# A change to a kernel

A Trainium2 kernel in raw Bass. Each change is traced through the code before it is run; then its result is given, and at the end why.

## The inputs

From the reference program:

~~~python
kernel_name = 'mk_gnn_resnorm_d4_gnn_r64_9af2a5'
~~~

The reference program's inputs, by name, type and shape:

~~~text
x: float32 [10000, 512]
src: int32 [2500]
dst: int32 [2500]
edge_attr_20: float32 [2500, 20]
edge_attr_4: float32 [2500, 4]
edge_attr_64: float32 [2500, 64]
edge_weight: float32 [2500]
L0_gnn_W1: float32 [1088, 512]
L0_gnn_b1: float32 [512]
L0_gnn_W2: float32 [512, 512]
L0_gnn_b2: float32 [512]
L0_gnn_W3: float32 [1024, 512]
L0_gnn_b3: float32 [512]
L0_gnn_W4: float32 [512, 512]
L0_gnn_b4: float32 [512]
L0_gnn_gamma: float32 [512]
L0_gnn_beta: float32 [512]
L1_gnn_W_l: float32 [512, 512]
L1_gnn_b_l: float32 [512]
L1_gnn_W_r: float32 [512, 512]
L1_gnn_gamma: float32 [512]
L1_gnn_beta: float32 [512]
L2_gnn_w_in2f_s: float32 [128, 32]
L2_gnn_w_in2f_v: float32 [128, 32]
L2_gnn_W1: float32 [20, 32]
L2_gnn_b1: float32 [32]
L2_gnn_W2: float32 [32, 192]
L2_gnn_b2: float32 [192]
L2_gnn_w_f2o1_s: float32 [64, 128]
L2_gnn_w_f2o1_v: float32 [64, 128]
L2_gnn_w_f2o2_s: float32 [128, 128]
L2_gnn_w_f2o2_v: float32 [128, 128]
L3_gnn_W: float32 [512, 1536]
~~~

## The kernel

This version passes the check below. Parts that the changes do not touch are left out, as marked.

~~~python
from contextlib import ExitStack, contextmanager
import numpy as np
import concourse.bass as bass
from concourse import mybir
F32 = mybir.dt.float32
I32 = mybir.dt.int32
ALU = mybir.AluOpType
ACT = mybir.ActivationFunctionType
AX_X = mybir.AxisListType.X
P = 128
N = 10000
D = 512
KB = D // P
E = 2500
EDGE_TILES = -(-E // P)
LAST_START = E - P
OVERLAP = (EDGE_TILES - 1) * P - LAST_START
ROWS = 10240
NODE_TILES = ROWS // P
USED_TILES = -(-N // P)
LAST_VALID_TILE = N // P
GROUP = 4
COUNT = 16
GROUPS = EDGE_TILES // GROUP
# ... lines 25 to 27 left out
HEADS = 8
HD = D // HEADS
ATT = D + HEADS
LN_EPS = 1e-5
# ... lines 32 to 38 stand in the diff
ACT_SET = "natural_log_exp_and_others"
MISH_ONE = 10.0
class Shared:
    pass
def at_rows(index_column):
    return bass.IndirectOffsetOnAxis(ap=index_column, axis=0)
def message_phase(nc, k):
    k.sum0 = nc.dram_tensor("sum0_counted", [ROWS, D + COUNT], F32).ap()
    with phase(nc, "m_") as (sb, ps, sem), ExitStack() as ctx:
# ... lines 48 to 51 left out
        bias = sb("bias", [P, 2, KB])
# ... lines 53 to 65 left out
        p_S = ps("p_S", [P, D])
        PARTS, FILLS = 4, 10
        COUNTS = (3, 3, 2, 2, 3, 3, 0, 0)
        row_i = sb("row_i", [P, E], I32)
        col_f = sb("col_f", [P, 2, EDGE_TILES])
        repeated, unique_f = sb("repeated", [P, 2, EDGE_TILES]), sb("unique_f", [P, 2, EDGE_TILES])
        counted = sb("counted", [P, E // PARTS])
# ... lines 73 to 79 left out
        y4, cut = sb("y4", [P, EDGE_TILES, 4]), sb("cut", [P, EDGE_TILES])
# ... lines 81 to 86 left out
        const_done, v, src_rows_used, unique_done = sem("const"), sem("setup_v"), sem("src_rows_used"), sem("unique")
# ... lines 88 to 93 left out
        c_done, c_out, s_done, s_out, scattered = (
            sem("c_done"), sem("c_out"), sem("s_done"), sem("s_out"), sem("scattered0"))
# ... lines 96 to 103 left out
        CHUNKS = len(chunk)
        STEPS = CHUNKS // GROUPS
# ... lines 106 to 109 left out
        def _(sp):
            sp.dma_start(k.index[:, 0, :], k.src_cols).then_inc(cols_in, 16)
            sp.dma_start(k.index[:, 1, :], k.dst_cols).then_inc(cols_in, 16)
# ... lines 113 to 340 left out
        def _(dve):
# ... lines 342 to 377 left out
            def count(n):
                t, part = n // PARTS, n % PARTS
# ... lines 380 to 460 left out
        def sem(name):
            sems.append(nc.alloc_semaphore(prefix + name))
            return sems[-1]
# ... lines 464 to 467 left out
def row_scale(pool, k, var, mean, tmp, rstd, shift, done, base, norms=1):
    factor, add = (1.0, LN_EPS) if norms == 1 else (1.0 + LN_EPS + LN_EPS ** 2, LN_EPS ** 3)
# ... lines 470 to 477 left out
def dense_phase(nc, k):
    k.p = nc.dram_tensor("p_rows", [ROWS + 16, D], F32).ap()
    k.state = nc.dram_tensor("state", [ROWS, STATE], F32).ap()
    k.update = nc.dram_tensor("update", [ROWS, D], F32).ap()
    with phase(nc, "d_") as (sb, ps, sem), ExitStack() as ctx:
# ... lines 483 to 488 left out
        stats, mv, small = two("stats", (P, 2, 6)), two("mv", (P, 2, 2)), two("small", (P, 2, 4))
# ... lines 490 to 498 left out
        o_done, xb_done, y_done, st_done, mv_done, sc_done, yn_done, xbeta_done, yg_done, zz_done = (
# ... lines 500 to 521 left out
        def rows(table, i):
# ... lines 523 to 607 left out
        def _(act):
# ... lines 609 to 620 left out
            def normalise_y(i, b):
# ... lines 622 to 624 left out
                nc.scalar.activation(yn[b][:, :], y[b][:, :], ACT.Identity, bias=small[b][:, 0, 2:3],
                                     scale=small[b][:, 0, 1:2]).then_inc(yn_done, 1)
            def u_turned_out(i, b):
# ... lines 628 to 630 left out
                nc.scalar.activation(uT[b][:, :, :], p_uT[:, :].rearrange("p (c n) -> p c n", c=KB), ACT.Copy,
                                     scale=-2.0).then_inc(uT_done, 1)
# ... lines 633 to 643 left out
            def normalise_x1(i, b):
# ... lines 645 to 648 left out
                nc.scalar.activation(x1[b][:, :], zz[b][:, :], ACT.Identity, bias=small[b][:, 1, 2:3],
                                     scale=small[b][:, 1, 1:2]).then_inc(x1_done, 1)
# ... lines 651 to 759 left out
def aggregate_phase(nc, k):
    with phase(nc, "a_") as (sb, ps, sem), ExitStack() as ctx:
        T, LINKS = EDGE_TILES, EDGE_TILES // 2
# ... lines 763 to 766 left out
        gamma, beta, bl, mean, var, tmp = (sb(n, [P, D])[:, :] for n in ("gamma", "beta", "bl", "mean", "var", "tmp"))
        rows_i = sb("rows_i", [P, E], I32)
        cross = sb("cross", [P, LINKS, P])
        SCRATCH = 5
        equal = k.dst_rows_sb[:, T - SCRATCH:T, :].rearrange("p t d -> p (t d)")
        col_f, one_f, out_f, seen, twin = (
            sb("col_f", [P, 2, T]), sb("one_f", [P, 2, T]), sb("out_f", [P, T]), sb("seen", [P, T]), sb("twin", [P, LINKS]))
# ... lines 774 to 857 left out
        def _(act):
# ... lines 859 to 880 left out
            nc.scalar.activation(tmp, mean, ACT.Square).then_inc(mean_sq, 1)
# ... lines 882 to 884 left out
            nc.scalar.activation(var, var, ACT.Exp, scale=-0.5).then_inc(dev_done, 1)
        @block.vector
        def _(dve):
# ... lines 888 to 895 left out
            def ready(ins):
                setup[0] += 1
                ins.then_inc(cols, 1)
                dve.wait_ge(cols, setup[0])
# ... lines 900 to 904 left out
            for g in range(LINKS):
                mask = nc.vector.tensor_scalar(cross[:, g, :], rows_i[:, 2 * g * P:(2 * g + 1) * P],
                                               col_f[:, 1, 2 * g + 1:2 * g + 2], None, ALU.is_equal)
                if g < LINKS - 1:
                    mask.then_inc(cross_done, 1)
            ready(mask)
            dve.sem_inc(dst_used, 1)
            ready(nc.vector.tensor_reduce(twin[:, :], cross[:, :, :], AX_X, ALU.max))
            nc.vector.memset(cross[0:OVERLAP, LINKS - 1, :], 0.0).then_inc(cross_done, 1)
            odd = lambda buf: buf.rearrange("p (g a) -> p g a", a=2)[:, :, 1:2]
            away = one_f[:, 1, :]
            wide = lambda col: col.rearrange("p (g a) -> p g a", a=1)
            ready(nc.vector.tensor_scalar(odd(out_f[:, :]), odd(away), float(N), None, ALU.is_ge))
            ready(nc.vector.tensor_tensor(wide(twin[:, :]), wide(twin[:, :]), odd(out_f[:, :]), ALU.max))
            ready(nc.vector.tensor_scalar(odd(out_f[:, :]), odd(col_f[:, 1, :]), other_row[:, 0:1], -1.0, ALU.subtract,
                                          ALU.mult))
            ready(nc.vector.tensor_tensor(odd(out_f[:, :]), odd(out_f[:, :]), wide(twin[:, :]), ALU.mult))
# ... lines 922 to 930 stand in the diff
            nc.vector.tensor_copy(k.unique[:, 1, :], out_f[:, :]).then_inc(firsts, 1)
            for t in range(T):
                dve.wait_ge(new_in[t % 4], 16 * (t // 4 + 1))
# ... lines 934 to 943 left out
            step(nc.vector.tensor_scalar(mean, p_sum[:, :], 1.0 / N, None, ALU.mult))
            dve.wait_ge(mean_sq, 1)
            step(nc.vector.scalar_tensor_tensor(out=var, in0=p_sq[:, :], scalar=1.0 / N, in1=tmp,
                                                op0=ALU.mult, op1=ALU.subtract))
            step(nc.vector.tensor_scalar(var, var, 0.0, LN_EPS, ALU.max, ALU.add))
# ... lines 949 to 954 left out
def tail_buffers(nc, k):
    k.tail = ExitStack()
    sb = lambda name, shape: k.tail.enter_context(nc.sbuf_tensor("pair_" + name, shape, F32, side="right"))
    sem = lambda name: k.tail.enter_context(nc.semaphore("pair_" + name))
# ... lines 959 to 961 left out
        some(ROW_BUFS, n, [P, 2]) for n in ("total", "neg", "ss", "rstd", "shift"))
# ... lines 963 to 965 left out
    k.pair_p_in, k.pair_gone, k.pair_filled, k.pair_added = (
        [sem(f"{n}{i}") for i in range(ROW_BUFS)] for n in ("p_in", "gone", "filled", "added"))
    k.quotient, k.quotient_steps, k.quotient_done = sb("quotient", [P, D]), sem("quotient_steps"), sem("quotient")
    k.pair_x1_in = [sem(f"x1_in{i}") for i in range(2)]
    k.pair_scaled, k.pair_shifted, k.pair_leaky, k.pair_y, k.pair_ready, k.tile_squared, k.tile_sc, k.tile_out = (
        sem(n) for n in ("scaled", "shifted", "leaky", "y", "ready", "squared", "sc", "out"))
# ... lines 972 to 976 left out
def reciprocal_deviation(nc, k, act, var, neg_mean, rstd, shift, done, base, norms=1, over=1):
    n = var.shape[-1]
    col = 0 if norms == 1 else 1
    nc.scalar.activation(rstd, var, ACT.Ln, bias=k.eps[:, col:col + 1], scale=norm_factors(norms)[0] / over
                         ).then_inc(done, 1)
    act.wait_ge(done, base + 1)
    nc.scalar.activation(rstd, rstd, ACT.Exp, scale=-0.5).then_inc(done, 1)
    act.wait_ge(done, base + 2)
    for i in range(n):
# ... lines 986 to 998 stand in the diff
    assert done == 2 * PAIRS
    return tiles
def rows_of_pair(table, j):
    return table[j * 2 * P:(j + 1) * 2 * P, :].rearrange("(p a) d -> p a d", a=2)
def pair_load_p(nc, k, sp, j):
    if j >= ROW_BUFS:
        sp.wait_ge(k.pair_gone[j % ROW_BUFS], 16 * (j // ROW_BUFS))
    sp.dma_start(k.pair_rows[j % ROW_BUFS][:, :, :], rows_of_pair(k.p, j)).then_inc(k.pair_p_in[j % ROW_BUFS], 16)
def filled_times(j):
# ... lines 1008 to 1017 stand in the diff
    b = j % ROW_BUFS
    pool.wait_ge(k.pair_filled[b], 16 * filled_times(j))
    nc.gpsimd.dma_start(k.pair_rows[b][:, :, :], rows_of_pair(k.p, j), accum_op=ALU.add).then_inc(k.pair_added[b], 16)
# ... lines 1021 to 1024 left out
def pair_store(nc, k, sp, j):
    sp.wait_ge(k.tile_out, 2 * (j + 1))
    sp.dma_start(rows_of_pair(k.out, j), k.pair_rows[j % ROW_BUFS][:, :, :]).then_inc(k.pair_gone[j % ROW_BUFS], 16)
def pair_leaky(nc, k, dve, j):
    b = j % ROW_BUFS
    a = k.pair_rows[b][:, :, :]
    wide = lambda row: row[:, :].rearrange("p (a d) -> p a d", a=1).to_broadcast([P, 2, D])
    if j < PLAIN:
# ... lines 1033 to 1035 left out
    nc.vector.tensor_tensor(a, a, wide(k.bn_scale), ALU.mult).then_inc(k.pair_scaled, 1)
    dve.wait_ge(k.pair_scaled, j + 1)
    if j < PLAIN:
        nc.vector.tensor_tensor(a, a, wide(k.bn_shift), ALU.add).then_inc(k.pair_shifted, 1)
# ... lines 1040 to 1042 left out
def pair_means(nc, k, dve, j):
# ... lines 1044 to 1046 left out
    for s in range(2):
        row = k.pair_rows[b][:, s, :]
        nc.vector.scalar_tensor_tensor(out=row, in0=k.pair_x1[j % 2][:, s, :], scalar=2.0, in1=row, op0=ALU.mult,
                                       op1=ALU.add, accum_out=k.pair_total[b][:, s:s + 1]).then_inc(k.pair_y, 1)
# ... lines 1051 to 1053 left out
def tile_normalise(nc, k, act, u):
    j, s = u // 2, u % 2
    b, one = j % ROW_BUFS, slice(s, s + 1)
    row, neg = k.pair_rows[b][:, s, :], k.pair_neg[b][:, one]
# ... lines 1058 to 1063 left out
    nc.scalar.activation(row, row, ACT.Identity, bias=k.pair_shift[b][:, one], scale=k.pair_rstd[b][:, one]
                         ).then_inc(k.tile_out, 1)
def edge_rows_phase(nc, k):
    tail_buffers(nc, k)
    with phase(nc, "e_") as (sb, ps, sem), ExitStack() as ctx:
        T = EDGE_TILES
# ... lines 1070 to 1073 left out
        total, neg, squares, rstd, shift = (
            [sb(f"{n}{i}", [P, 2]) for i in range(2)] for n in ("total", "neg", "squares", "rstd", "shift"))
        scratch = [sb(f"scratch{i}", [P, D]) for i in range(2)]
        edge, part, sumT = ([sb(f"{n}{i}", [P, w]) for i in range(2)]
                            for n, w in (("edge", 8 * F), ("part", 3 * F), ("sumT", 2 * P)))
        update = [sb(f"update{i}", [P, D]) for i in range(4)]
        o1v, o1vT, o2v = sb("o1v", [P, B]), sb("o1vT", [B, P]), sb("o2v", [B, B])
        w_s, w_low, w_high = (k.pair_scratch[:, i * B:(i + 1) * B] for i in range(3))
        p_T, p_F, p_S, p_U = ([ps(f"p_{n}{i}", [P, D]) for i in range(2)] for n in "TFSU")
        w_in = sem("w_in")
        other_in = [sem(f"other_in{i}") for i in range(4)]
        dst_scaled, src_scaled, shifted, leaky, y_done, ready, squared, sc, x2_done = (
            sem(n) for n in ("dst_scaled", "src_scaled", "shifted", "leaky", "y", "ready", "squared", "sc", "x2"))
        turned, turned_out, feat, s_part, v_part, dot, edge_done, s_done, s_out, u_done, u_out = (
            sem(n) for n in ("turned", "turned_out", "feat", "s_part", "v_part", "dot", "edge", "s_done", "s_out",
# ... lines 1089 to 1091 left out
        def rows_of(u):
            return (k.dst_rows_sb, k.src_rows_sb)[u % 2][:, u // 2, :]
# ... lines 1094 to 1097 left out
        def _(sp):
# ... lines 1099 to 1103 left out
            sp.dma_start(w_s[0:2 * F, :], k.L2_o1s).then_inc(w_in, 16)
            sp.dma_start(k.o2s[:, :], k.L2_o2s).then_inc(o1v_in, 16)
            for j in range(PLAIN):
# ... lines 1107 to 1113 stand in the diff
            def gather(u):
                if u >= 4:
                    if u % 2 == 0:
# ... lines 1117 to 1120 left out
                pool.indirect_dma_start(other[u % 4][:, :], None, table[:, :],
                                        at_rows(k.index[:, side, u // 2:u // 2 + 1])).then_inc(other_in[u % 4], 16)
            def scatter(t):
# ... lines 1124 to 1126 left out
                pool.indirect_dma_start(k.update[:, :], at_rows(k.unique[:, 0, t:t + 1]), update[t % 4][:, :], None,
                                        compute_op=ALU.add).then_inc(scattered, 16)
# ... lines 1129 to 1144 left out
        def _(dve):
            wide = lambda row: row[:, :].rearrange("p (a d) -> p a d", a=1).to_broadcast([P, 2, D])
            def norm(t):
# ... lines 1148 to 1157 left out
                nc.vector.tensor_tensor(a[b][:, :, :], a[b][:, :, :], wide(k.bn_shift), ALU.add).then_inc(shifted, 1)
# ... lines 1159 to 1172 left out
                nc.vector.tensor_scalar(neg[b][:, :], total[b][:, :], -1.0 / D, None, ALU.mult).then_inc(ready, 1)
            def message(t):
# ... lines 1175 to 1178 left out
                if t >= 2:
                    dve.wait_ge(s_done, t - 1)
# ... lines 1181 to 1191 left out
                nc.vector.tensor_reduce(e4[:, 0, 1, :], part[b][:, :].rearrange("p (c f) -> p f c", c=3), AX_X,
                                        ALU.add).then_inc(edge_done, 1)
# ... lines 1194 to 1201 left out
            scale, small, n = k.bn_scale[:, :], a[0][:, 0, :], 0
# ... lines 1203 to 1211 left out
        def _(act):
            def x2_rows(t):
# ... lines 1214 to 1222 left out
                for s in range(2):
                    nc.scalar.activation(rows_of(2 * t + s), y[b][:, s, :], ACT.Identity, bias=shift[b][:, s:s + 1],
                                         scale=rstd[b][:, s:s + 1]).then_inc(x2_done, 1)
# ... lines 1226 to 1258 left out
        def _(pe):
# ... lines 1260 to 1277 left out
            def tile_sums(t):
# ... lines 1279 to 1287 left out
                last.then_inc(s_done, 1)
# ... lines 1289 to 1319 left out
def values_phase(nc, k):
    with phase(nc, "f_") as (sb, ps, sem), ExitStack() as ctx:
        T, ROWS_AHEAD, STEPS = EDGE_TILES, 4, EDGE_TILES + 4
        y = [sb(f"y{i}", [P, 2, D]) for i in range(ROWS_AHEAD)]
        logs, pos = (sb(n, [P, 2, B]) for n in ("logs", "pos"))
        ssp, sspT = ([sb(f"{n}{i}", [P, 2, B]) for i in range(2)] for n in ("ssp", "sspT"))
        total, neg, squares, rstd, shift = (
            [sb(f"{n}{i}", [P, 2]) for i in range(2)] for n in ("total", "neg", "squares", "rstd", "shift"))
        scratch = sb("scratch", [P, D])
        slots = lambda first, n: k.same_dst[:, first:first + n, :].rearrange("p t e -> p (t e)")
        head_rows, prod, q = slots(0, 8).rearrange("p (h e) -> p h e", h=HEADS), slots(8, KB), slots(12, KB)
        srcT = k.same_dst[:, 16:20, :]
        dstT = [k.column_acc[:, i, :].rearrange("p (c e) -> p c e", c=KB) for i in range(2)]
        cand = k.filters[:, :, :, :].rearrange("p t c f -> p (t c f)")[:, KB * 2 * D:KB * 2 * D + HEADS * P].rearrange(
            "p (h e) -> p h e", h=HEADS)
        away, scoresT = sb("away", [P, P]), sb("scoresT", [HEADS, P])
# ... lines 1336 to 1342 stand in the diff
        rows_in = [sem(f"rows_in{i}") for i in range(ROWS_AHEAD)]
        turned, turned_out, logs_done, pos_done, ssp_done, ssp_turned, ssp_out, second_done, second_out, y_done = (
            sem(n) for n in ("turned", "turned_out", "logs", "pos", "ssp", "ssp_turned", "ssp_out", "second",
                             "second_out", "y"))
        ready, squared, sc, x3_done = (sem(n) for n in ("ready", "squared", "sc", "x3"))
        q_done, q_out, k_done, prod_done, aw_done, aw_turned, aw_out, spread_done, away_done, cand_done = (
# ... lines 1349 to 1367 stand in the diff
            return (k.src_rows_sb, k.dst_rows_sb)[s][:, t, :]
        def state_parts(buf):
            return buf[:, 0:ATT].rearrange("p (h f) -> p h f", h=HEADS)
        block = ctx.enter_context(nc.Block())
        @block.sync
        def _(sp):
            sp.dma_start(k.wqk, k.L3_W[:, 0:2 * D].rearrange("(c p) n -> p c n", p=P)).then_inc(k.wqk_in, 16)
            sp.dma_start(k.wv[:, :, :], k.L3_W[:, 2 * D:3 * D].rearrange("(c p) n -> p c n", p=P)).then_inc(k.wqk_in, 16)
            for j in range(PAIRS):
                if j + 2 < PAIRS:
                    pair_load_x1(nc, k, sp, j + 2)
                if j:
                    pair_store(nc, k, sp, j - 1)
# ... lines 1381 to 1388 stand in the diff
                if t >= ROWS_AHEAD:
                    pool.wait_ge(x3_done, 2 * (t - ROWS_AHEAD) + 2)
                for s in range(2):
                    pool.indirect_dma_start(y[t % ROWS_AHEAD][:, s, :], None, k.update[:, :],
                                            at_rows(k.index[:, s, t:t + 1])).then_inc(rows_in[t % ROWS_AHEAD], 16)
            def gather_state(t):
                if t:
                    pool.wait_ge(gone, 16 * t)
                pool.indirect_dma_start(old[t % 2][:, 0:STATE], None, k.state[:, :],
                                        at_rows(k.index[:, 0, t:t + 1])).then_inc(old_in, 16)
            def scatter_state(t):
# ... lines 1400 to 1405 stand in the diff
            nc.gpsimd.memset(head_rows[0:HEADS, :, :], 0.0).then_inc(heads_set, 1)
            pool.wait_ge(heads_set, 1)
            nc.gpsimd.affine_select(head_rows[0:HEADS, :, :], head_rows[0:HEADS, :, :], pattern=[[1, HEADS], [0, P]],
                                    base=0, channel_multiplier=-1, compare_op=ALU.not_equal, fill=1.0
                                    ).then_inc(heads_set, 1)
            given = HERE[0]
            for step in range(STEPS):
                t = step - 4
                if 0 <= t < T:
                    scatter_state(t)
                    if t + 1 < T:
                        gather_state(t + 1)
# ... lines 1418 to 1449 stand in the diff
                pe.wait_ge(x3_done, 2 * t + s + 1)
                if t:
# ... lines 1452 to 1473 left out
            def product(out, xT, w, done):
                for c in range(KB):
                    last = nc.tensor.matmul(out[:, :], xT[:, c, :], w[:, c, :], start=(c == 0), stop=(c == KB - 1))
                last.then_inc(done, 1)
            def queries(t):
                pe.wait_ge(turned_out, 2 * t + 1)
                if t:
                    pe.wait_ge(vw_done, t - 1)
                    pe.wait_ge(q_out, t)
                product(p_qv, srcT, k.wqk[:, :, 0:D], q_done)
# ... lines 1484 to 1488 left out
            def turn_scores(t):
                pe.wait_ge(aw_done, t + 1)
                nc.tensor.transpose(p_k[0:HEADS, 0:P], k.scores[:, t, :], k.ident[:, :]).then_inc(aw_turned, 1)
# ... lines 1492 to 1498 stand in the diff
                    last = nc.tensor.matmul(p_S[:, h // 4, (h % 4) * P:(h % 4 + 1) * P], head_rows[0:HEADS, h, :],
                                            scoresT[:, :], start=True, stop=True)
                last.then_inc(spread_done, 1)
            def values(t):
                pe.wait_ge(q_out, min(t + 2, T))
                if t:
                    pe.wait_ge(vw_done, t)
                product(p_qv, dstT[t % 2], k.wv, v_done)
            def tile_sums(t):
                pe.wait_ge(vw_done, t + 1)
                pe.wait_ge(weighed, t + 1)
                pe.wait_ge(cand_done, t + 1)
                for half in range(2):
                    hs = slice(half * HEADS // 2, (half + 1) * HEADS // 2)
                    last = nc.tensor.matmul(p_S[:, half, 0:ATT // 2].rearrange("p (h f) -> p h f", h=HEADS // 2),
                                            k.same_src[:, t, :], both[:, hs, :], start=True, stop=True)
                last.then_inc(s_done, 1)
# ... lines 1516 to 1538 left out
        def _(act):
            def x3_turned_out(t, s):
# ... lines 1541 to 1543 left out
                if s == 1 and t >= 2:
                    act.wait_ge(v_done, t - 1)
# ... lines 1546 to 1548 left out
            def logarithms(t):
                act.wait_ge(rows_in[t % ROWS_AHEAD], 32 * (t // ROWS_AHEAD + 1))
                if t:
                    act.wait_ge(ssp_done, t)
                nc.scalar.activation(logs[:, :, :], y[t % ROWS_AHEAD][:, :, 0:B], ACT.Abs).then_inc(logs_done, 1)
                act.wait_ge(logs_done, 3 * t + 1)
                nc.scalar.activation(logs[:, :, :], logs[:, :, :], ACT.Exp, scale=-1.0).then_inc(logs_done, 1)
                act.wait_ge(logs_done, 3 * t + 2)
                nc.scalar.activation(logs[:, :, :], logs[:, :, :], ACT.Ln, bias=1.0).then_inc(logs_done, 1)
# ... lines 1558 to 1567 left out
            def x3_squares(t, s):
                b, u = t % 2, 2 * t + s
                act.wait_ge(ready, t + 1)
# ... lines 1571 to 1574 left out
            def x3_rows(t):
# ... lines 1576 to 1578 left out
                for s in range(2):
                    nc.scalar.activation(rows_of(t, s), y[t % ROWS_AHEAD][:, s, :], ACT.Identity, bias=shift[b][:, s:s + 1],
                                         scale=rstd[b][:, s:s + 1]).then_inc(x3_done, 1)
            def query_out(t):
# ... lines 1583 to 1585 left out
                nc.scalar.activation(q[:, :], p_qv[:, :], ACT.Copy, scale=float(HD) ** -0.5).then_inc(q_out, 1)
            def scores_out(t):
# ... lines 1588 to 1590 left out
                nc.scalar.activation(scoresT[:, :], p_k[0:HEADS, 0:P], ACT.Copy).then_inc(aw_out, 1)
            def away_from(t):
# ... lines 1593 to 1595 left out
                nc.scalar.activation(away[:, :], same, ACT.Copy, bias=-BIG, scale=BIG).then_inc(away_done, 1)
            def weights(t):
                act.wait_ge(less_done, t + 1)
                if t:
                    act.wait_ge(s_done, t)
                nc.scalar.activation(both[:, :, HD], less[:, :], ACT.Exp).then_inc(weighed, 1)
# ... lines 1602 to 1609 stand in the diff
                a, b, c, d, e = step, step - 1, step - 2, step - 3, step - 4
                early, between = (TILES[step] + 2) // 3, (TILES[step] + 1) // 3
                late = HERE[step - 1] if step else 0
                if 0 <= d < T:
                    away_from(d)
# ... lines 1615 to 1622 stand in the diff
                    tile_normalise(nc, k, act, u)
                if 0 <= c < T:
                    query_out(c)
# ... lines 1626 to 1629 left out
                for u in range(unit + early, unit + early + between):
                    tile_normalise(nc, k, act, u)
                if a < T:
# ... lines 1633 to 1652 stand in the diff
                dve.wait_ge(logs_done, 3 * t + 3)
                if t:
                    dve.wait_ge(ssp_done, t)
                nc.vector.tensor_scalar(pos[:, :, :], y[t % ROWS_AHEAD][:, :, 0:B], 0.0, None, ALU.max).then_inc(pos_done, 1)
# ... lines 1657 to 1659 left out
                nc.vector.scalar_tensor_tensor(out=ssp[t % 2][:, :, :], in0=logs[:, :, :], scalar=-LOG2, in1=pos[:, :, :],
                                               op0=ALU.add, op1=ALU.add).then_inc(ssp_done, 1)
            def residual(t):
                b, rows = t % 2, y[t % ROWS_AHEAD]
                dve.wait_ge(second_out, t + 1)
                for s in range(2):
                    nc.vector.scalar_tensor_tensor(out=rows[:, s, :], in0=rows[:, s, :], scalar=1.0, in1=rows_of(t, s),
                                                   op0=ALU.mult, op1=ALU.add, accum_out=total[b][:, s:s + 1]
                                                   ).then_inc(y_done, 1)
                dve.wait_ge(y_done, 2 * t + 2)
                if t >= 2:
                    dve.wait_ge(x3_done, 2 * t - 2)
                nc.vector.tensor_scalar(neg[b][:, :], total[b][:, :], -1.0 / D, None, ALU.mult).then_inc(ready, 1)
            def scores(t):
# ... lines 1674 to 1679 left out
                nc.vector.tensor_reduce(k.scores[:, t, :], prod[:, :].rearrange("p (h f) -> p h f", h=HEADS), AX_X,
                                        ALU.add).then_inc(aw_done, 1)
            def tile_maximum(t):
                top = old[t % 2][:, STATE:STATE + HEADS]
                dve.wait_ge(spread_done, t + 1)
                dve.wait_ge(away_done, t + 1)
                if t:
                    dve.wait_ge(top_done, t)
                nc.vector.tensor_tensor(cand[:, :, :], p_S[:, :, :].rearrange("p a (h e) -> p (a h) e", h=HEADS // 2),
                                        away[:, :].rearrange("p (a e) -> p a e", a=1).to_broadcast([P, HEADS, P]),
                                        ALU.add).then_inc(cand_done, 1)
                dve.wait_ge(cand_done, t + 1)
# ... lines 1692 to 1709 stand in the diff
                dve.wait_ge(top_done, t + 1)
                nc.vector.tensor_tensor(top, buf[:, ATT:STATE], buf[:, STATE:STATE + HEADS], ALU.max
# ... lines 1712 to 1743 stand in the diff
                if 0 <= b < T:
                    residual(b)
                if 0 <= d < T:
                    tile_maximum(d)
# ... lines 1748 to 1790 stand in the diff
PASSED = ["L0_gnn_W1", "L0_gnn_b1", "L0_gnn_W2", "L0_gnn_b2", "L0_gnn_W3", "L0_gnn_b3", "L0_gnn_W4", "L0_gnn_b4",
          "L0_gnn_gamma", "L0_gnn_beta", "L1_gnn_W_l", "L1_gnn_b_l", "L1_gnn_W_r", "L1_gnn_gamma", "L1_gnn_beta",
          "L2_gnn_w_in2f_s", "L2_gnn_w_in2f_v", "L2_gnn_W1", "L2_gnn_b1", "L2_gnn_W2", "L2_gnn_b2",
          "L2_gnn_w_f2o1_s", "L2_gnn_w_f2o1_v", "L2_gnn_w_f2o2_s", "L2_gnn_w_f2o2_v", "L3_gnn_W"]
DEBUG = 0
def build(nc, args, out, debug=None):
# ... lines 1797 to 1807 left out
    k.cut = args["edge_weight_t"]
# ... lines 1809 to 1837 left out
    with ExitStack() as ctx:
        ctx.enter_context(nc.allow_non_contiguous_dma(reason="bias columns and strided weights"))
        sb = lambda name, shape, dt=F32: ctx.enter_context(nc.sbuf_tensor(name, shape, dt))
        sem = lambda name: ctx.enter_context(nc.semaphore(name))
        k.ident, k.ones, k.minus_half = sb("ident", [P, P]), sb("ones", [P, P]), sb("minus_half", [P, 4])
        k.index, k.unique = sb("index", [P, 2, EDGE_TILES], I32), sb("unique", [P, 2, EDGE_TILES], I32)
# ... lines 1844 to 1847 left out
        k.filters = sb("filters", [P, EDGE_TILES, 8, F])
# ... lines 1849 to 1856 left out
        k.src_rows_sb, k.dst_rows_sb = sb("src_rows_sb", [P, EDGE_TILES, D]), sb("dst_rows_sb", [P, EDGE_TILES, D])
        k.scores = sb("scores", [P, EDGE_TILES, HEADS])
# ... lines 1859 to 1861 left out
            [sb(f"plain_{n}{i}", [P, w]) for i in range(2)] for n, w in (("stats", 6), ("mv", 2)))
# ... lines 1863 to 1865 left out
        k.plain_p_in, k.plain_x1_in, k.plain_gone = (
            [sem(f"plain_{n}{i}") for i in range(PLAIN_BUFS)] for n in ("p_in", "x1_in", "gone"))
        k.plain_scaled, k.plain_shifted, k.plain_leaky, k.plain_y, k.plain_st, k.plain_mv_done, k.plain_sc, k.plain_out = (
            sem("plain_" + n) for n in ("scaled", "shifted", "leaky", "y_done", "st", "mv_done", "sc", "out"))
# ... lines 1870 to 1906 left out
~~~

## The check

Each version is built for the chip and then run in the instruction-level simulator with its race detector on. The run must end, and the outputs must be finite and agree with the reference within bounds. A version can fail by a data race, a semaphore race, a deadlock, NaN or inf, wrong values, a read of memory that it has not written, or a refusal by the build. The simulator fills memory that was never written with NaN and refuses most reads of bytes that still belong to an earlier tile.

## Change 1, to the kernel above

~~~diff
--- before.py
+++ after.py
@@ -32,7 +32,7 @@
 PLAIN_BUFS = 0
 PAIRS = NODE_TILES // 2
 ROW_BUFS = 4
-PLAIN = 3
+PLAIN = 4
 STATE = ATT + HEADS
 LOG2 = 0.6931471805599453
 BIG = 3.0e38
@@ -922,9 +922,10 @@
             ready(nc.vector.tensor_tensor(odd(away), odd(out_f[:, :]), odd(col_f[:, 1, :]), ALU.add))
             nc.vector.tensor_copy(link[:, :], away).then_inc(linked, 1)
             dve.wait_ge(src_in, 16)
-            ready(nc.vector.memset(seen[:, 0:1], 0.0))
-            for t in range(1, T):
-                ready(nc.vector.tensor_scalar(equal[:, 0:t * P], rows_i[:, 0:t * P], col_f[:, 0, t:t + 1], None,
+            ready(nc.vector.memset(seen[:, T - 1:T], 0.0))
+            for t in range(T - 1):
+                later = min((t + 1) * P, LAST_START)
+                ready(nc.vector.tensor_scalar(equal[:, later:E], rows_i[:, later:E], col_f[:, 0, t:t + 1], None,
                                               ALU.is_equal, ALU.add, accum_out=seen[:, t:t + 1]))
             ready(nc.vector.tensor_scalar(seen[:, :], seen[:, :], float(ROWS), None, ALU.mult))
             ready(nc.vector.tensor_tensor(out_f[:, :], seen[:, :], one_f[:, 0, :], ALU.add))
@@ -986,13 +987,13 @@
         nc.scalar.activation(shift[:, i:i + 1], neg_mean[:, i:i + 1], ACT.Copy, scale=rstd[:, i:i + 1]).then_inc(done, 1)
     act.wait_ge(done, base + 2 + n)
 def plain_plan(steps):
-    plan = [3, 3, 2, 2] + [2 - i % 2 for i in range(steps - 6)] + [1, 2]
+    plan = [2] * (steps - 4) + [0] * 4
     assert sum(plan) == PAIRS
     return plan
 def tile_plan(plan):
     given, done, tiles = 0, 0, []
     for step in range(len(plan) + 1):
-        n = given - done if step < 5 or step == len(plan) else min(given - done, 3)
+        n = given - done if step < 5 or step == len(plan) else min(given - done, 4)
         tiles.append(n)
         done += n
         given += 2 * (plan[step] if step < len(plan) else 0)
@@ -1008,10 +1009,7 @@
     return len([i for i in range(PLAIN, j + 1) if i % ROW_BUFS == j % ROW_BUFS])
 def pair_fill(nc, k, sp, j):
     b = j % ROW_BUFS
-    if j >= ROW_BUFS:
-        sp.wait_ge(k.pair_gone[b], 16 * (j // ROW_BUFS))
-    else:
-        sp.wait_ge(k.quotient_done, 1)
+    sp.wait_ge(k.pair_gone[b], 16 * (j // ROW_BUFS))
     sp.dma_start(k.pair_rows[b][:, :, :], k.quotient[:, :].rearrange("p (a d) -> p a d", a=1).to_broadcast([P, 2, D])
                  ).then_inc(k.pair_filled[b], 16)
 def pair_add_p(nc, k, pool, j):
@@ -1107,7 +1105,6 @@
                 pair_load_p(nc, k, sp, j)
             for j in range(2):
                 pair_load_x1(nc, k, sp, j)
-            pair_fill(nc, k, sp, PLAIN)
             sp.wait_ge(scattered, 16 * T)
         @block.gpsimd
         def _(pool):
@@ -1336,7 +1333,7 @@
         less, both = sb("less", [P, HEADS]), sb("both", [P, HEADS, HD + 1])
         old = [sb(f"old{i}", [P, STATE + HEADS]) for i in range(2)]
         new, part = sb("new", [P, STATE]), sb("part", [P, HEADS, HD + 1])
-        fall, factor = sb("fall", [P, 2, HEADS]), sb("factor", [P, 2, HEADS])
+        fall, factor = sb("fall", [P, HEADS]), sb("factor", [P, HEADS])
         p_T = [ps(f"p_T{i}", [P, D]) for i in range(2)]
         p_O, p_R, p_qv, p_k = (ps("p_" + n, [P, D]) for n in ("O", "R", "qv", "k"))
         p_S = ps("p_S", [P, 2, D])
@@ -1349,19 +1346,15 @@
             sem(n) for n in ("q_done", "q_out", "k_done", "prod", "aw", "aw_turned", "aw_out", "spread", "away",
                              "cand"))
         top_done, less_done, heads_set = (sem(n) for n in ("top", "less", "heads_set"))
-        weighed, v_done, vw_done, s_done, old_in, new_top, fall_done, factors, scaled, part_done, merged, gone = (
+        weighed, v_done, vw_done, s_done, old_in, new_top, fall_done, factors, scaled, merged, gone = (
             sem(n) for n in ("weighed", "v_done", "vw", "s_done", "old_in", "new_top", "fall", "factors", "scaled",
-                             "part", "merged", "gone"))
-        G, SUM_BUFS = T // 2, 3
-        sums = [k.filters[:, :, :, :].rearrange("p t c f -> p (t c f)")[:, i * 2 * STATE:(i + 1) * 2 * STATE].rearrange(
-            "p (s w) -> p s w", s=2) for i in range(SUM_BUFS)]
-        inv = [sb(f"inv{i}", [P, 2, HEADS]) for i in range(2)]
-        o_stats, o_mv = ([sb(f"o_{n}{i}", [P, 2, w]) for i in range(2)] for n, w in (("stats", 6), ("mv", 2)))
-        o_neg, o_rstd, o_shift = ([sb(f"o_{n}{i}", [P, 2]) for i in range(2)] for n in ("neg", "rstd", "shift"))
-        sums_in = [sem(f"sums_in{i}") for i in range(SUM_BUFS)]
-        out_gone = [sem(f"out_gone{i}") for i in range(ROWS_AHEAD)]
-        inv_done, att, o_y_done, st, mv_done, o_ready, o_sc, out_done = (
-            sem(n) for n in ("inv", "att", "o_y", "st", "mv", "o_ready", "o_sc", "out"))
+                             "merged", "gone"))
+        inv = sb("inv", [P, HEADS])
+        o_stats, o_mv = ([sb(f"o_{n}{i}", [P, w]) for i in range(2)] for n, w in (("stats", 6), ("mv", 2)))
+        o_neg, o_rstd, o_shift = ([sb(f"o_{n}{i}", [P, 1]) for i in range(2)] for n in ("neg", "rstd", "shift"))
+        inv_done, att, o_y_done, st, mv_done, o_ready, o_sc, out_done, out_gone = (
+            sem(n) for n in ("inv", "att", "o_y", "st", "mv", "o_ready", "o_sc", "out", "out_gone"))
+        WRITTEN = (0, 8, T - 3, T)
         HERE = plain_plan(STEPS)
         TILES = tile_plan(HERE)
         def rows_of(t, s):
@@ -1381,8 +1374,7 @@
                 if ROW_BUFS <= j + 3 < PAIRS:
                     pair_fill(nc, k, sp, j + 3)
             pair_store(nc, k, sp, PAIRS - 1)
-            for b in range(ROWS_AHEAD):
-                sp.wait_ge(out_gone[b], 32 * len(range(b, G, ROWS_AHEAD)))
+            sp.wait_ge(out_gone, 16 * T)
         @block.gpsimd
         def _(pool):
             def gather_rows(t):
@@ -1400,6 +1392,10 @@
                 pool.wait_ge(merged, t + 1)
                 pool.indirect_dma_start(k.state[:, :], at_rows(k.unique[:, 0, t:t + 1]), new[:, :], None
                                         ).then_inc(gone, 16)
+            def scatter_out(t):
+                pool.wait_ge(out_done, t + 1)
+                pool.indirect_dma_start(k.out[:, :], at_rows(k.unique[:, 1, t:t + 1]), k.src_rows_sb[:, t, :], None,
+                                        bounds_check=N - 1, oob_is_err=False).then_inc(out_gone, 16)
             gather_rows(0)
             gather_rows(1)
             gather_state(0)
@@ -1418,32 +1414,15 @@
                 if step + 2 < T:
                     gather_rows(step + 2)
                 if step + 1 < STEPS:
-                    for j in range(given, given + HERE[step + 1]):
+                    for j in range(max(given, PLAIN), given + HERE[step + 1]):
                         pair_add_p(nc, k, pool, j)
                     given += HERE[step + 1]
-            pool.wait_ge(gone, 16 * T)
-            def gather_sums(g):
-                if g >= SUM_BUFS:
-                    pool.wait_ge(att, 2 * (g - SUM_BUFS + 1))
-                for s in range(2):
-                    pool.indirect_dma_start(sums[g % SUM_BUFS][:, s, :], None, k.state[:, :],
-                                            at_rows(k.index[:, 0, 2 * g + s:2 * g + s + 1])
-                                            ).then_inc(sums_in[g % SUM_BUFS], 16)
-            def scatter_rows(g):
-                for s in range(2):
-                    t = 2 * g + s
-                    pool.wait_ge(out_done, t + 1)
-                    pool.indirect_dma_start(k.out[:, :], at_rows(k.unique[:, 1, t:t + 1]), y[g % ROWS_AHEAD][:, s, :],
-                                            None, bounds_check=N - 1, oob_is_err=False
-                                            ).then_inc(out_gone[g % ROWS_AHEAD], 16)
-            for g in range(SUM_BUFS):
-                gather_sums(g)
-            for b in range(ROW_BUFS):
-                pool.wait_ge(k.pair_gone[b], 16 * (PAIRS // ROW_BUFS))
-            for g in range(G):
-                if g + SUM_BUFS < G:
-                    gather_sums(g + SUM_BUFS)
-                scatter_rows(g)
+                if step == STEPS - 3:
+                    for b in range(ROW_BUFS):
+                        pool.wait_ge(k.pair_gone[b], 16 * (PAIRS // ROW_BUFS))
+                if step >= STEPS - 3:
+                    for i in range(WRITTEN[step - STEPS + 3], WRITTEN[step - STEPS + 4]):
+                        scatter_out(i)
         @block.tensor
         def _(pe):
             def turn_x3(t, s):
@@ -1492,7 +1471,7 @@
             def spread_scores(t):
                 pe.wait_ge(aw_out, t + 1)
                 if t:
-                    pe.wait_ge(part_done, t)
+                    pe.wait_ge(merged, t)
                 else:
                     pe.wait_ge(heads_set, 2)
                 for h in range(HEADS):
@@ -1602,8 +1581,14 @@
             def state_factors(t):
                 act.wait_ge(fall_done, t + 1)
                 if t:
-                    act.wait_ge(part_done, t)
-                nc.scalar.activation(factor[:, :, :], fall[:, :, :], ACT.Exp).then_inc(factors, 1)
+                    act.wait_ge(scaled, t)
+                nc.scalar.activation(factor[:, :], fall[:, :], ACT.Exp).then_inc(factors, 1)
+            def source_rows(t):
+                b, row = t % 2, k.src_rows_sb[:, t, :]
+                act.wait_ge(o_ready, t + 1)
+                reciprocal_deviation(nc, k, act, o_mv[b][:, 1:2], o_neg[b], o_rstd[b][:, :], o_shift[b], o_sc, 3 * t)
+                nc.scalar.activation(row, row, ACT.Identity, bias=o_shift[b][:, 0:1], scale=o_rstd[b][:, 0:1]
+                                     ).then_inc(out_done, 1)
             nc.scalar.preload_act_table_set(ACT_SET)
             unit = 0
             for step in range(STEPS + 1):
@@ -1615,8 +1600,6 @@
                 if 0 <= c < T:
                     x3_turned_out(c, 0)
                     x3_turned_out(c, 1)
-                if 0 <= e < T:
-                    state_factors(e)
                 if 0 <= b < T:
                     ssp_turned_out(b)
                 for u in range(unit, unit + early):
@@ -1633,20 +1616,16 @@
                     logarithms(a)
                 if 0 <= d < T:
                     weights(d)
+                    state_factors(d)
                 if 0 <= b < T:
                     x3_squares(b, 0)
                     x3_squares(b, 1)
                     x3_rows(b)
+                if 0 <= e < T:
+                    source_rows(e)
                 for u in range(unit + early + between, unit + TILES[step]):
                     tile_normalise(nc, k, act, u)
                 unit += TILES[step]
-            for g in range(G):
-                b, rows = g % 2, y[g % ROWS_AHEAD]
-                act.wait_ge(o_ready, g + 1)
-                reciprocal_deviation(nc, k, act, o_mv[b][:, :, 1], o_neg[b], o_rstd[b][:, :], o_shift[b], o_sc, 4 * g)
-                for s in range(2):
-                    nc.scalar.activation(rows[:, s, :], rows[:, s, :], ACT.Identity, bias=o_shift[b][:, s:s + 1],
-                                         scale=o_rstd[b][:, s:s + 1]).then_inc(out_done, 1)
         @block.vector
         def _(dve):
             def softplus(t):
@@ -1692,18 +1671,6 @@
                 if t >= 2:
                     dve.wait_ge(fall_done, t - 1)
                 nc.vector.tensor_reduce(top, cand[:, :, :], AX_X, ALU.max).then_inc(top_done, 1)
-                dve.wait_ge(top_done, t + 1)
-                if t:
-                    dve.wait_ge(weighed, t)
-                nc.vector.tensor_tensor(less[:, :], k.scores[:, t, :], top, ALU.subtract).then_inc(less_done, 1)
-            def weigh_values(t):
-                dve.wait_ge(v_done, t + 1)
-                dve.wait_ge(weighed, t + 1)
-                if t:
-                    dve.wait_ge(s_done, t)
-                nc.vector.tensor_tensor(both[:, :, 0:HD], p_qv[:, :].rearrange("p (h f) -> p h f", h=HEADS),
-                                        both[:, :, HD:HD + 1].to_broadcast([P, HEADS, HD]), ALU.mult
-                                        ).then_inc(vw_done, 1)
             def new_maximum(t):
                 buf, top = old[t % 2], new[:, ATT:STATE]
                 dve.wait_ge(old_in, 16 * (t + 1))
@@ -1712,32 +1679,57 @@
                                         ).then_inc(new_top, 1)
                 dve.wait_ge(new_top, t + 1)
                 if t:
+                    dve.wait_ge(weighed, t)
+                nc.vector.tensor_tensor(less[:, :], k.scores[:, t, :], top, ALU.subtract).then_inc(less_done, 1)
+                if t:
                     dve.wait_ge(factors, t)
-                nc.vector.tensor_tensor(fall[:, :, :], buf[:, ATT:STATE + HEADS].rearrange("p (a h) -> p a h", a=2),
-                                        top.rearrange("p (a h) -> p a h", a=1).to_broadcast([P, 2, HEADS]),
-                                        ALU.subtract).then_inc(fall_done, 1)
+                nc.vector.tensor_tensor(fall[:, :], buf[:, ATT:STATE], top, ALU.subtract).then_inc(fall_done, 1)
+            def weigh_values(t):
+                dve.wait_ge(v_done, t + 1)
+                dve.wait_ge(weighed, t + 1)
+                if t:
+                    dve.wait_ge(s_done, t)
+                nc.vector.tensor_tensor(both[:, :, 0:HD], p_qv[:, :].rearrange("p (h f) -> p h f", h=HEADS),
+                                        both[:, :, HD:HD + 1].to_broadcast([P, HEADS, HD]), ALU.mult
+                                        ).then_inc(vw_done, 1)
             def merge(t):
-                wide = lambda i: factor[:, i, :].rearrange("p (h a) -> p h a", a=1).to_broadcast([P, HEADS, HD + 1])
+                wide = factor[:, :].rearrange("p (h a) -> p h a", a=1).to_broadcast([P, HEADS, HD + 1])
                 dve.wait_ge(factors, t + 1)
+                nc.vector.tensor_tensor(state_parts(new), state_parts(old[t % 2]), wide, ALU.mult
+                                        ).then_inc(scaled, 1)
+                dve.wait_ge(scaled, t + 1)
                 dve.wait_ge(s_done, t + 1)
-                nc.vector.tensor_tensor(state_parts(new), state_parts(old[t % 2]), wide(0), ALU.mult
-                                        ).then_inc(scaled, 1)
-                if t:
-                    dve.wait_ge(merged, t)
-                nc.vector.tensor_tensor(
-                    part[:, :, :].rearrange("p (a h) f -> p a h f", a=2),
-                    p_S[:, :, 0:ATT // 2].rearrange("p a (h f) -> p a h f", h=HEADS // 2),
-                    wide(1).rearrange("p (a h) f -> p a h f", a=2), ALU.mult).then_inc(part_done, 1)
-                dve.wait_ge(scaled, t + 1)
-                dve.wait_ge(part_done, t + 1)
-                nc.vector.tensor_tensor(state_parts(new), state_parts(new), part[:, :, :], ALU.add).then_inc(merged, 1)
+                halves = new[:, 0:ATT].rearrange("p (a w) -> p a w", a=2)
+                nc.vector.tensor_tensor(halves, halves, p_S[:, :, 0:ATT // 2], ALU.add).then_inc(merged, 1)
+            def attend(t):
+                b, row, mean = t % 2, k.src_rows_sb[:, t, :], part[:, :, 0:HD]
+                dve.wait_ge(merged, t + 1)
+                if t:
+                    dve.wait_ge(att, t)
+                nc.vector.reciprocal(inv[:, :], state_parts(new)[:, :, HD]).then_inc(inv_done, 1)
+                dve.wait_ge(inv_done, t + 1)
+                if t:
+                    dve.wait_ge(o_y_done, t)
+                nc.vector.tensor_tensor(mean, state_parts(new)[:, :, 0:HD],
+                                        inv[:, :].rearrange("p (h a) -> p h a", a=1).to_broadcast([P, HEADS, HD]),
+                                        ALU.mult).then_inc(att, 1)
+                dve.wait_ge(att, t + 1)
+                nc.vector.tensor_tensor(row.rearrange("p (h f) -> p h f", h=HEADS), mean,
+                                        row.rearrange("p (h f) -> p h f", h=HEADS), ALU.add).then_inc(o_y_done, 1)
+                dve.wait_ge(o_y_done, t + 1)
+                if t >= 2:
+                    dve.wait_ge(out_done, t - 1)
+                nc.vector.bn_stats(o_stats[b][:, :], row).then_inc(st, 1)
+                dve.wait_ge(st, t + 1)
+                nc.vector.bn_aggr(o_mv[b][:, :], o_stats[b][:, :]).then_inc(mv_done, 1)
+                dve.wait_ge(mv_done, t + 1)
+                nc.vector.tensor_scalar(o_neg[b][:, :], o_mv[b][:, 0:1], -1.0, None, ALU.mult).then_inc(o_ready, 1)
             pair = 0
             for step in range(STEPS):
                 a, b, c, d, e = step, step - 1, step - 2, step - 3, step - 4
                 if 0 <= d < T:
                     scores(d)
                 if 0 <= e < T:
-                    new_maximum(e)
                     merge(e)
                 if HERE[step]:
                     pair_leaky(nc, k, dve, pair)
@@ -1748,43 +1740,16 @@
                 if HERE[step]:
                     pair_means(nc, k, dve, pair)
                 if 0 <= d < T:
+                    new_maximum(d)
                     weigh_values(d)
                 if a < T:
                     softplus(a)
+                if 0 <= e < T:
+                    attend(e)
                 for j in range(pair + 1, pair + HERE[step]):
                     pair_leaky(nc, k, dve, j)
                     pair_means(nc, k, dve, j)
                 pair += HERE[step]
-            dve.wait_ge(x3_done, 2 * T)
-            for g in range(G):
-                b, c, rows = g % 2, g % SUM_BUFS, y[g % ROWS_AHEAD]
-                heads = [sums[c][:, s, 0:ATT].rearrange("p (h f) -> p h f", h=HEADS) for s in range(2)]
-                dve.wait_ge(sums_in[c], 32 * (g // SUM_BUFS + 1))
-                if g >= 2:
-                    dve.wait_ge(att, 2 * g - 2)
-                for s in range(2):
-                    nc.vector.reciprocal(inv[b][:, s, :], heads[s][:, :, HD]).then_inc(inv_done, 1)
-                dve.wait_ge(inv_done, 2 * g + 2)
-                if g >= ROWS_AHEAD:
-                    dve.wait_ge(out_gone[g % ROWS_AHEAD], 32 * (g // ROWS_AHEAD))
-                for s in range(2):
-                    nc.vector.tensor_tensor(
-                        rows[:, s, :].rearrange("p (h f) -> p h f", h=HEADS), heads[s][:, :, 0:HD],
-                        inv[b][:, s, :].rearrange("p (h a) -> p h a", a=1).to_broadcast([P, HEADS, HD]), ALU.mult
-                        ).then_inc(att, 1)
-                dve.wait_ge(att, 2 * g + 2)
-                nc.vector.tensor_tensor(rows[:, :, :], rows[:, :, :], k.src_rows_sb[:, 2 * g:2 * g + 2, :], ALU.add
-                                        ).then_inc(o_y_done, 1)
-                dve.wait_ge(o_y_done, g + 1)
-                if g >= 2:
-                    dve.wait_ge(out_done, 2 * g - 2)
-                for s in range(2):
-                    nc.vector.bn_stats(o_stats[b][:, s, :], rows[:, s, :]).then_inc(st, 1)
-                for s in range(2):
-                    dve.wait_ge(st, 2 * g + s + 1)
-                    nc.vector.bn_aggr(o_mv[b][:, s, :], o_stats[b][:, s, :]).then_inc(mv_done, 1)
-                dve.wait_ge(mv_done, 2 * g + 2)
-                nc.vector.tensor_scalar(o_neg[b][:, :], o_mv[b][:, :, 0], -1.0, None, ALU.mult).then_inc(o_ready, 1)
 def attended_rows_phase(nc, k):
     k.tail.close()
 TABLES = [("sum0", D), ("x1", D), ("p", D), ("sum2", 8 * F), ("sum3", ATT), ("max3", HEADS)]
~~~

### Trace

1. The diff, in order.
 - `PLAIN` 3→4.
 - Aggregate phase: `seen` now counts later equal sources instead of earlier ones, using `equal[:, later:E]`.
 - `plain_plan` becomes `[2]*(steps-4)+[0]*4`, and the `tile_plan` cap becomes 4.
 - `pair_fill` always waits on `pair_gone`; `pair_fill(PLAIN)` leaves the edge phase.
 - `fall`, `factor` shrink to [P, HEADS]; `part_done`, `sums`, `sums_in` and the per-slot `out_gone` go.
 - Sync, Pool, PE, ACT and DVE bodies: the second pass over `k.state` is replaced by `source_rows`, `attend` and `scatter_out`.

2. Sizes. E=2500, so EDGE_TILES=20, LAST_START=2372, OVERLAP=60, STEPS=24, PAIRS=40. `[2]*20+[0]*4` sums to 40, so the assert holds. Tiles: given after step s is 2·sum. Step 0 gives 0, step 1 gives 4, and every step to 20 gives 4 (the cap is not binding), with 0 after that. The total is 80, in step with `assert done == 2 * PAIRS`.

3. Fill with PLAIN=4 and ROW_BUFS=4. `pair_fill(j)` is called when `ROW_BUFS <= j+3 < PAIRS`, so it runs for pairs 4 to 39. For pair 4, `pair_gone[0] >= 16` is met by the store of pair 0. Sync at loop j=1 issues `pair_store(0)` and then fill(4). Pairs 0..3 are loaded by `pair_load_p` in the edge phase (`for j in range(PLAIN)`), one per buffer. `filled_times(4)` counts i in range(4,5) with i%4==0, which is 1. Pool's `pair_add_p` skips j<4 through `max(given, PLAIN)`. Is `quotient_done` still needed? Fill reads `k.quotient` from Sync in the values phase. Its writer is in the edge phase's DVE, and whether a barrier separates the phases is on unprinted lines. Even without one, fill(4) follows the store of pair 0, whose rows passed `pair_leaky` on the DVE after the edge phase's DVE work. The order carries through `tile_out`.

4. Add order on Pool. `pair_add_p` at step s is for pairs of step s+1: at step 1, pairs 4 and 5. Pool step 1 waits for `pair_filled[0]>=16`, hence the store of pair 0, hence ACT's `tile_normalise` of tiles 0,1, which are in ACT's step 1 (TILES[1]=4). Does ACT step 1 need Pool past step 1? ACT step 1 runs `logarithms(1)`, fed by gather_rows(1), issued at the start. In Pool step s, fills for pairs 2(s+1), 2(s+1)+1 need the stores of pairs 2(s-1), 2(s-1)+1, which are tiles of ACT step s. Pool's earlier work in step s is scatter_state(s-4), gather_state and gather_rows(s+2). ACT step s tiles need pairs from DVE step s-1, and `a=s` rows were gathered at Pool step s-2. Of the adds, DVE step s waits only on those from Pool step s-1. Sync fill(j+3) at loop j comes after store(j-1), so fill(2s+3) follows store(2s-1), matching.

5. Late ACT work in step s: source_rows(e=s-4) sits before the last third of tiles. It waits `o_ready >= t+1` from DVE `attend(s-4)` in DVE step s. DVE step s before attend has scores(d), merge(e), pair_leaky/means of its first pair, residual(b), tile_maximum(d), new_maximum(d), weigh_values(d), softplus(a). Softplus(a) needs `logs_done` of a, which ACT issues before `weights(d)`. Fine. new_maximum(d) needs `old_in >= 16(d+1)`: gather_state(d) with d=s-3 is issued by Pool at step s when t=s-4, after `scatter_state(s-4)`, which waits `merged >= s-3`. Merge(s-4) is at the start of DVE step s. Pool reaches step s after its step s-1 adds, which need ACT tiles of step s-1. No cycle.

6. Does ACT step s source_rows require Pool step s? Through new_maximum(d), yes, only the early part (gather_state). Pool's adds of step s need tiles of ACT step s, including the last third, which follow source_rows. DVE attend(s-4) does not need those adds. ACT's weights(d) needs `less_done` from new_maximum(d), which is after DVE's residual, tile_maximum. tile_maximum(d) needs `spread_done` and `away_done`, from ACT scores_out/away_from early in the step. The PE's order of spread_scores is partly unprinted; its new wait `merged >= t` is met by merge(t-1) at the start of the same DVE step.

7. `state_factors(d)` waits `fall_done >= t+1`, and from `if t`, `scaled >= t`. new_maximum(t) waits `factors >= t` before overwriting `fall`, `weighed >= t` before overwriting `less`. merge(t) waits `factors >= t+1`, so `factor` written after `scaled >= t` is safe.

8. Is `new` overwritten while still read? new_maximum(d=t) writes `new[:, ATT:STATE]` in DVE step t+3, while attend(t-1) runs later in that step and reads columns 0:ATT. Columns ATT:STATE are read by scatter_state(t-1). The guard against that scatter is `old_in >= 16(t+1)`: gather_state(t) is issued after Pool's `gone >= 16 t`, so scatter t-1 has landed. merge(t) in the next DVE step writes 0:ATT after attend(t-1) on the same queue, whose read is ordered by `o_y_done`/`att` chains: attend(t-1) waits `att >= t` and onward. new_maximum's own read of `new` by `less` and `fall` is before: `less` and `fall` of t-1 completed via `weighed`, `factors`, which merge(t-1) consumed.

9. Rescaling: the weights now use exp(score − running maximum), so only the old state needs `factor`, and p_S is added directly. `halves` splits 520 columns in 2×260, matching `p_S[:, :, 0:ATT // 2]`. Only one input is PSUM. p_S is overwritten by spread_scores(t+1) only after `merged >= t+1`. Both SBUF and PSUM operands start at partition 0.

10. Semantics: does attend at tile t see the complete sum for a node? A source appearing again in a later tile has a partial sum at t. `seen` now counts later equal sources, and adds ROWS to `out_f`; the result goes to `k.unique[:, 1, :]`, so rows with a later repeat exceed N-1 and `bounds_check=N - 1` drops them. For t=18, later=min(2432, 2372)=2372, so tile 19 is covered, including its 60-column overlap with tile 18. Tile 18 starts at 2304 and ends 2432, so columns 2372..2431 include tile 18's own edges.

11. Consequence in tile 18: partitions 68..127 are edges 2372..2431, which compare equal to themselves, hence are dropped. Tile 19's partitions 0..59 hold these edges again (`rows_i` of width E, last tile starting at 2372). Should tile 19 write them? `one_f[:, 0, :]` may redirect the overlap: `memset(cross[0:OVERLAP, LINKS - 1, :], 0.0)` suggests tile 19's first 60 partitions are masked as duplicates. The base is "one_f[:, 0, :]" before adding, and how it is filled for tile 19's overlap is not printed. If it is marked ≥N there, the source would be dropped in both places.

12. Follow that. `one_f` is a copy of `k.unique`, whose `k.unique[:, 0, t]` is used by the update and state scatters, where duplicates inside a tile must be unique. The accumulate scatter must not add tile 19's overlap twice, yet k.same_src sums per tile could mask it instead.13. The printed code is compatible with an unmasked tile 19. `later` is clamped at LAST_START on purpose so that tile 19's copy is the one written. That copy's state row is gathered after tile 18's scatter, its x3 row is the same, and its running maximum is at least tile 18's. The lines that fill `one_f[:, 0, :]` are left out, so no failure can be rested on them. Duplicates within tile 19 are left to that same base column.

14. Are the x3 rows ready for `attend`? The explicit `x3_done, 2 * T` wait is gone. For t≤17, `residual(t+2)` waits `x3_done >= 2t+2` one step earlier. For t=18 and 19 the link is transitive: `turn_x3` waits `x3_done`, `queries` and `values` follow, and DVE's `v_done` wait in `weigh_values(t)` precedes attend(t). The same chain orders PE's read of the row before attend overwrites it.

15. Small buffers. `inv` is rewritten after `att >= t`, `part` after `o_y_done >= t`, and `o_stats`, `o_mv`, `o_neg` of slot b after `out_done >= t-1`, which is tile t-2. `reciprocal_deviation` with n=1 makes 3 increments, so base `3 * t` is exact. `new` is written before attend reads it through `merged >= t+1`.

16. Output stores. At step 21 Pool waits `pair_gone[b] >= 160`, ten stores per buffer. Pair 39's tiles are normalised in ACT step 20, which needs nothing from Pool step 21. Scatters 0..7, 8..16, 17..19 run at steps 21, 22, 23, and tile 19's `out_done` comes in ACT step 23 after scatter_state(19). The Sync wait `16 * T` counts 20 scatters. `k.src_rows_sb[:, t, :]` is not rewritten afterwards. Kept destinations are distinct across tiles, so these scatters need no mutual order.

17. Space: `sums` was a view, and every resized buffer shrinks. The new pair-3 load in the edge phase goes to `pair_rows[3]`, which that phase already filled before; whether `k.pair_scratch` shares those bytes is not printed.

18. Weighing: no cycle, unmet wait or unguarded buffer follows from the printed lines. The riskiest new access is the early scatter of `k.src_rows_sb[:, t, :]` into `k.out`, closed by `pair_gone`, `out_done` and the later-repeat `seen`. The remaining doubt is wrong values from the 60-row overlap. The forecast is a pass.

Verdict before the run: it passes the check (chance of passing: 75 in 100).

### Result

The version passed the check. It also gave the right result on a Trainium2 chip.

## Why change 1 passed

A near version failed with a data race:

~~~text
RaceCondition: Single-core race (core 0)
READ(pair_rows2) without proper synchronization with prior op WRITE(pair_rows2) that updates pair_p_in2 to 16, but this READ only waited on pair_p_in2 >= 0 since its last clear or decrement (816 increments before that are not counted). Both are SDMA packets (numbered per (queue, engine) ring, over the whole run, in the order their producers registered them): prior is packets on HWDGE queue of SP (qSPDynamicHW) engines 0,1,2,3,4,5,6,7,8,9,10,11,12,13,14,15 (#680 on engine 0); current is packets on SWDGE queue 0 (qPoolDynamic) engines 0,1,2,3,4,5,6,7,8,9,10,11,12,13,14,15 (#187 on engine 0): dif [cut]
[cut]
~~~

From that version to this one:

~~~diff
--- before.py
+++ after.py
@@ -1415,5 +1415,5 @@
                     gather_rows(step + 2)
                 if step + 1 < STEPS:
-                    for j in range(given, given + HERE[step + 1]):
+                    for j in range(max(given, PLAIN), given + HERE[step + 1]):
                         pair_add_p(nc, k, pool, j)
                     given += HERE[step + 1]
~~~

The likeliest place to break was the Pool loop over `pair_add_p`. The new `plain_plan` gives `HERE[0]` = 2, so `given` starts at 2 while `PLAIN` is 4. Without `max(given, PLAIN)`, step 0 would run `range(2, 4)` and accumulate onto pairs 2 and 3, which the edge phase loads with `pair_load_p`. For those, `filled_times(j)` counts an empty range, so `16 * filled_times(j)` is 0 and the wait holds back nothing. With the clamp, step 0 is `range(4, 4)`, empty, and step 1 starts at pair 4, which does have a fill.

The near version lacks only this clamp. Its message names the SWDGE read of `pair_rows2` against the SP write that takes `pair_p_in2` to 16, with an effective wait of 0: the accumulate into pair 2 reads its destination while the load may still be landing. If the load landed first, p would also be added twice (from the code; not run).

The deciding rule is in the Trainium skill's DMA page: an accumulating DMA must wait for the semaphore of an earlier DMA on the same bytes. The message confirms the breach.

Before the change `plan = [3, 3, 2, 2]...` made `given` 3, equal to `PLAIN = 3`, so `range(given, ...)` skipped the loaded pairs by itself.

The trace in hindsight. Step 3 decided the case: it noted that Pool "skips j<4 through `max(given, PLAIN)`" and counted `filled_times(4)` as 1. It did not run the count for pairs 2 and 3, where it is 0, so it did not show what the clamp prevents, and step 18 named a different access as riskiest.

Steps 11 to 13 rested on left-out lines: what fills `one_f[:, 0, :]`, and step 12's claim that it is a copy of `k.unique[:, 0, :]`. Step 17 left open whether `k.pair_scratch` shares bytes with the row buffers. The simulator pass and the right result on the chip settle, for this test, that tile 19's copy of the 60 overlapping edges is written correctly; the aliasing doubt did not show as a fault.

To carry over. When a schedule table and the count of specially loaded buffers change together, recompute where each consuming loop starts, and check that no trip relies for its order on a wait whose computed threshold is 0.
